# A change to a kernel

A Trainium2 kernel in raw Bass. Each change is traced through the code before it is run; then its result is given, and at the end why.

## The inputs

From the reference program:

~~~python
kernel_name = 'mk_flamingo_gated_d1_seqx_r4_f23f47'
~~~

The reference program's inputs, by name, type and shape:

~~~text
x: float32 [32, 112, 256]
ctx_1024: float32 [32, 375, 256]
g_xattn: float32 [1]
g_ffn: float32 [1]
L0_xattn_Wq: float32 [256, 256]
L0_xattn_bq: float32 [256]
L0_xattn_Wk: float32 [256, 256]
L0_xattn_bk: float32 [256]
L0_xattn_Wv: float32 [256, 256]
L0_xattn_bv: float32 [256]
L0_xattn_Wo: float32 [256, 256]
L0_xattn_bo: float32 [256]
L0_ffn_r1_w: float32 [128, 262]
L0_ffn_r1_b: float32 [128]
L0_ffn_r2_w: float32 [32, 128]
L0_ffn_w_up: float32 [32, 1024, 256]
L0_ffn_w_down: float32 [32, 256, 512]
L0_ffn_a_up: float32 [16, 256, 256]
L0_ffn_a_down: float32 [16, 256, 128]
~~~

## The kernel

This version passes the check below. Parts that the changes do not touch are left out, as marked.

~~~python
from contextlib import ExitStack
import numpy as np
import concourse.bass as bass
from concourse import mybir
F32 = mybir.dt.float32
BF16 = mybir.dt.bfloat16
I32 = mybir.dt.int32
ALU = mybir.AluOpType
ACT = mybir.ActivationFunctionType
X = mybir.AxisListType.X
NB, T, C = 32, 112, 256
NH, DH = 16, 16
WINDOW = 128
assert T <= WINDOW
GB = 4
NG = NB // GB
NT = GB * T
HU = 4
NU = NH // HU
GU = GB * NU
NE, NGRP, INTER, AINTER = 32, 16, 512, 128
# ... lines 22 to 24 left out
assert GB * QR == 128
TOKENS = NB * T
CAP = int(1.25 * TOKENS / NE)
HC = CAP // 2
ROW = C + NE
FIND = 8
FINDS = -(-CAP // FIND)
PAD = FIND * FINDS
HALF = PAD // 2
WAKE = 8
assert HALF % FIND == 0 and HC <= HALF
NCH, CHB = 4, NB // 4
GROUP_OF = (4, 4, 8, 16)
LISTS = len(GROUP_OF)
FIRST_OF = [sum(GROUP_OF[:g]) for g in range(LISTS + 1)]
assert FIRST_OF[LISTS] == NE
# ... lines 41 to 53 left out
LIST_AT = [(at, g, STARTED[g] + n) for g, steps in LIST_STEPS.items() for n, at in enumerate(steps)]
assert all(STARTED[g] + len(steps) >= LIST_PARTS for g, steps in LIST_STEPS.items())
DIGITS, DBITS, ROUNDS, CANDS = 3, 10, 5, 3
# ... lines 57 to 62 left out
KE = INTER // 128
KD = KE + 1
WE_COLS = 2 * 2 * INTER + KE * C
# ... lines 66 to 69 left out
for _name, _n in (("ident", 128), ("cos", T), ("sin", T), ("causal", T), ("parity", 2),
                  ("rev", NE), ("chunk", 128), ("seek", PAD), ("spare", 2), ("share", 1)):
    TAB[_name] = slice(_at, _at + _n)
# ... lines 73 to 94 left out
BOUND_COLS = (CANDS + 1) * ROUNDS + CANDS + 1
# ... lines 96 to 104 left out
for _n in LAYOUTS:
    LAY[_n] = (slice(LAY_COLS, LAY_COLS + _n), slice(LAY_COLS + _n, LAY_COLS + _n + 1))
# ... lines 107 to 132 left out
def wait(eng, sem, value):
    if not (isinstance(value, int) and value <= 0):
        eng.wait_ge(sem, value)
# ... lines 136 to 140 left out
class Chain:
# ... lines 142 to 148 left out
            then(self.eng)
    def enter(self, trip, per_trip):
        self.outer = self.base + self.n
        self.base, self.n, self.per_trip = self.outer + trip * per_trip, 0, per_trip
    def leave(self, trips):
        assert self.n == self.per_trip, (self.sem, self.n, self.per_trip)
        self.base, self.n = self.outer + trips * self.per_trip, 0
FRONT = [(0, "K", 0), (2, "K", 1), (3, "V", 0), (4, "X", 0), (5, "X", 1), (6, "Q", 0), (8, "Q", 1), (11, "V", 1)]
FRONT_FIRST = [(0, "K", 0), (1, "K", 1), (2, "V", 0), (4, "X", 0), (5, "X", 1), (6, "Q", 0), (7, "Q", 1), (9, "V", 1)]
ROTATE_FIRST = (0, 1, 6, 7)
WARM_FIRST = {("X", 1): 3, ("V", 1): 14}
LN1_FIRST, BIAS_FIRST = 0, 8
OUT = [(NU * b + 9, "O", b) for b in range(GB)]
ROUTE = [(GU + 10, "T", 0), (GU + 11, "T", 1), (GU + 14, "S", 0), (GU + 15, "H", 0)]
HIDDEN = ROUTE[-1][0] - GU
KINDS = (FRONT, OUT, ROUTE)
FIRST = (0, 0, 1)
STEPS = GU
TURN, WEIGH, DENOM, SUMS, ATT = 2, 5, 6, 7, 8
ROTATE = (1, 5, 7, 9)
EMPTIED = (0, 2)
LN1_STATS, LN1_APPLY = 0, 2
LN1_SECOND = (2, 3)
LN2_STATS, LN2_APPLY = 4, 8
XF_STATS = {10: ("mean", "min"), 12: ("max", "zeros")}
SIZES = 9
LOGITS = {1: (0, 1), 3: (2, 3), 7: (4, 5), 20: (6,)}
EARLY_ROWS = (slice(0, 16), slice(16, 24), slice(24, 28))
SHIFTED, RAISED = (3, 7, 22), (4, 8, 22)
PARTS = 9
CHOOSE = {5: ((0, 0), (0, 1)), 7: ((0, 2),), 9: ((0, 3), (0, 4)), 13: ((0, 5),), 15: ((0, 6), (1, 0), (1, 1)),
          16: ((0, 7), (0, 8)), 18: ((1, 2),), 19: ((1, 3),), 20: ((1, 4),), 22: ((1, 5), (1, 6)),
          29: ((1, 7), (1, 8)), 30: tuple((2, part) for part in range(PARTS))}
HIDDEN_ROWS, HIDDEN_BANK = 11, 1
TABLES = 13
SETUP = 2
def at_step(s, lag, front, own, prev):
    found = []
    for kind, items in enumerate(KINDS):
        items = FRONT_FIRST if kind == 0 and not own else items
        for n, (when, what, j) in enumerate(items):
            when += lag
            if kind == 0:
                assert when < STEPS
                hit, back = front and when == s, -1
            else:
                hit, back = (own and when == s, 0) if when < STEPS else (prev and when - STEPS == s, 1)
            if hit:
                found.append((kind, back, what, j, n))
    return found
def unit_at(s, lag, own, prev):
    u = s - lag
    return [(0, u)] if u >= 0 and own and u < GU else [(1, u + GU)] if u < 0 and prev else []
BS, BO, BM = (0, 1, 2, 3), 4, (5, 6, 7)
BANKS_FIRST = {("K", 0): BM[0], ("K", 1): BM[1], ("V", 0): BM[2], ("X", 0): BS[2], ("X", 1): BS[3],
               ("Q", 0): BM[0], ("Q", 1): BM[1], ("V", 1): BO}
def head_of(k, j):
    return 8 * (j // 2) + 2 * k + j % 2
POOL_LINKS, DVE_LINKS = 22, 20
def signal(eng, ins, sem, value):
    ins.then_inc(sem, 1)
    eng.wait_ge(sem, value)
def build(nc, d):
    ctx = ExitStack()
    with ctx:
        program(nc, d, ctx)
def program(nc, d, ctx):
    def sb(name, shape, dt=F32):
        return ctx.enter_context(nc.sbuf_tensor(name, shape, dt))
    def sem(name):
        return ctx.enter_context(nc.semaphore(name))
# ... lines 220 to 223 left out
    we = [[sb(f"we{s}{j}", [128, WE_COLS]) for j in range(2)] for s in range(2)]
# ... lines 225 to 235 left out
    pairs = [ctx.enter_context(nc.psum_tensor(f"pair{i}", [128, 2, 512], F32)) for i in range(2)]
    banks = [pairs[i // 2][:, i % 2, :] for i in range(4)]
# ... lines 238 to 241 left out
    def take(parts, shape, dt=F32):
        n = int(np.prod(shape))
        words = n if dt in (F32, I32) else (n + 1) // 2
        a = arena[:, used[0]:used[0] + words]
        used[0] += words
        assert used[0] <= ARENA, used[0]
        a = a if dt == F32 else a.bitcast(dt)
        names = "abcd"[:len(shape)]
        if len(shape) > 1:
            a = a.rearrange(f"p ({' '.join(names)}) -> p {' '.join(names)}", **dict(zip(names, shape)))
        return a[0:parts]
    wq, wk, wv = (take(128, [2, C]) for _ in range(3))
    ctxt = [take(128, [2, NT]) for _ in range(2)]
    xin = take(T, [GB, C])
    xn = take(T, [GB, C])
    xnt = take(128, [2, NT])
    proj = [take(128, [NT]) for _ in range(2)]
    prot = [take(128, [NT]) for _ in range(2)]
    assert NG % 2 == 0
    qt = [take(128, [2, NT])]
    kt = [take(128, [2, NT])]
    free_early = used[0]
    qt.append(take(128, [2, NT]))
    kt.append(take(128, [2, NT]))
    wo = take(128, [2, C])
    bqk = take(128, [4])
    bvb, gbo = take(T, [C]), take(T, [C])
    r1t, r1s = take(128, [2, HID]), take(128, [GB, HID])
    r1b = take(128, [1])
    identb, causalb = take(T, [T], BF16), take(T, [T], BF16)
    half_pow = take(T, [8])
    mv1, mv2, mv3 = (take(T, [GB, 2]) for _ in range(3))
    rs1, rs2, tmp4 = (take(T, [GB]) for _ in range(3))
    bns = take(T, [GB, 6])
    kz = [take(128, [2, 2, T]) for _ in range(2)]
    vx = [take(T, [GB * NH // 2, 4, DH]) for _ in range(2)]
# ... lines 278 to 284 stand in the diff
    xf = take(T, [GB, C])
    st = take(T, [GB, QR])
    xft = we[1][0][:, 0:2 * NT].rearrange("p (c t) -> p c t", c=2)
    stt = we[1][0][:, 2 * NT:2 * NT + T]
    pcos = [we[1][1][:, i * NT:(i + 1) * NT] for i in range(2)]
    warm = we[1][0][0:T, 0:NT // 2]
    size = we[1][0][0:T, 3 * NT:3 * NT + GB * C].rearrange("p (b c) -> p b c", b=GB)
    used[0] = 0
    prb, w0, w1 = (take(T, [NB, NE]) for _ in range(3))
    top8, key8 = (take(T, [NB, 8]) for _ in range(2))
    sc = take(T, [CHB, NCH, NE])
    sc_flat = sc.rearrange("p j c e -> p (j c e)")
    col = [take(T, [NB]) for _ in range(4)]
    assert used[0] <= free_early
    se = take(128, [CHB * T])
    digit_bits = [take(128, [CHB * T], I32) for _ in range(DIGITS)]
    digit = [take(128, [CHB * T], F16) for _ in range(DIGITS)]
    live = [digit[0]] + [take(128, [CHB * T], F16) for _ in range(DIGITS - 1)]
    over = take(128, [CHB * T], F16)
    junk = [take(128, [CHB * T], F16) for _ in range(CANDS)]
    reached, scalar_cand = take(128, [CANDS + 1]), take(128, [2])
    cnt = take(128, [4], F16)
    found = take(128, [DIGITS])
    lay = take(128, [LAY_COLS])
# ... lines 309 to 314 left out
    at = [take(128, [PAD], I32).bitcast(mybir.dt.uint32) for _ in range(LISTS)]
# ... lines 316 to 340 left out
    s_proj, s_rot, s_rope, s_kz, s_v = (sem(n) for n in ("proj_ready", "rotated", "roped", "kz_ready", "v_ready"))
    s_s, s_mx, s_exp, s_ptr = sem("scores_ready"), sem("max_ready"), sem("exp_ready"), sem("probs_turned")
    s_pte = [sem("prt_even"), sem("prt_odd")]
    s_pv, s_rden, s_rdx, s_rt, s_rdent, s_att, s_x1 = (sem(n) for n in (
        "pv_done", "rden_ready", "rden_spread", "rden_turned", "rden_kept", "att_ready", "x1_ready"))
    s_ln2, s_rs2, s_mv3, s_st, s_xout, s_xfc = (sem(n) for n in (
        "ln2_stats", "rstd2", "xf_stats", "stats_ready", "x1_stored", "xf_kept"))
    s_mean, s_size, s_zc = sem("xf_mean"), sem("xf_sizes"), sem("zeros_counted")
    s_xft, s_ln2a = sem("xft_ready"), sem("xf_ready")
    s_dve, s_pool = sem("vector_chain"), sem("pool_chain")
    x_rows = d["x"].rearrange("(n p) c -> p n c", p=T)
    o_rows = d["out"][0:TOKENS, :].rearrange("(n p) c -> p n c", p=T)
    t_rows = d["rows"][0:TOKENS, :].rearrange("(n p) c -> p n c", p=T)
    block = ctx.enter_context(nc.Block())
    plain = Plain(sem("waits_carried"))
    GV = {}
    for s, per in ((s_mv1, 1), (s_rs1, 1), (s_xn, 1), (s_xb, 1), (s_xnt, 2), (s_proj, 4), (s_rot, 4),
                   (s_rope, 4), (s_kz, GB), (s_v, 2), (s_s, GU), (s_mx, GU // 2), (s_exp, GU), (s_ptr, GU),
                   (s_pte[0], GU // 2), (s_pte[1], GU // 2), (s_pv, GU // 2), (s_att, GB),
                   (s_rden, GB), (s_rdx, GB), (s_rt, GB), (s_rdent, GB), (s_x1, GB), (s_ln2, 1), (s_ln2a, 1), (s_mean, 1), (s_size, 1), (s_zc, 1), (s_rs2, 1), (s_mv3, 1), (s_st, 1),
                   (s_xft, 3), (s_xout, 16), (s_xfc, 16)):
        GV[s] = per * NG
    GV[s_xfc] += 1
    for kind in range(3):
        GV[s_m[kind]] = NG * len(KINDS[kind])
        GV[s_mf[kind]] = FIRST[kind] + NG * len(KINDS[kind])
    def attention_done(eng):
        for s, v in GV.items():
            eng.wait_ge(s, v)
    def rows_stored(eng):
        for s in (s_xout, s_xfc):
            eng.wait_ge(s, GV[s])
    def groups(eng_fori, body, chain=None, per_trip=0):
        body(-1, 1, True, False, False)
        body(0, 0, True, True, False)
        with eng_fori(0, (NG - 2) // 2) as i:
            if chain:
# ... lines 378 to 384 left out
    def keep_warm(times, weights, data, bank=BS[0]):
        for _ in range(times):
            nc.tensor.matmul(banks[bank][0:T, 0:NT], weights, data, start=True, stop=True)
# ... lines 388 to 393 left out
    def load_expert(e, j):
        for i in range(PIECES):
            cols = slice(i * PIECE, (i + 1) * PIECE)
            nc.sync.dma_start(we[j // 2][j % 2][:, cols], d["w_experts"][e][:, cols]).then_inc(w_sem[j], 16)
# ... lines 398 to 415 left out
    assert EARLY_ROWS[-1].stop == EARLY
    LATE = slice(EARLY, NB)
    def bound_at(r):
        at = r * (CANDS + 1) + CANDS
        return srt[:, at:at + 1]
    def ahead(r, first, n):
        at = BOUND_COLS + 4 * r + first
        return srt[:, at:at + n]
    def routing_scalar(act):
        def shifted_exp(rows, count):
            act.wait_ge(s_sub, count)
            nc.scalar.activation(w0[:, rows, :], w0[:, rows, :], ACT.Exp).then_inc(s_e, 1)
        shifted_exp(LATE, len(EARLY_ROWS) + 1)
        rows_stored(act)
        for h in range(2):
            act.wait_ge(s_set, h + 1)
            nc.scalar.copy(se[:, h * GB * T:(h + 1) * GB * T], banks[2 + h][:, 0:GB * T]).then_inc(s_kept, 1)
# ... lines 433 to 442 left out
        for g in range(1, LISTS):
            nc.scalar.copy(kept[g], list_bank(g)).then_inc(s_second, 1)
    def logits(pe, rows, bank, start=0):
        for b in range(rows.start, rows.stop):
            pe.wait_ge(s_mf[2], FIRST[2] + len(ROUTE) * (b // GB + 1))
            at = start + (b - rows.start) * NE
            last = nc.tensor.matmul(banks[bank][0:T, at:at + NE], hpre[:, b * T:(b + 1) * T], r2t[:],
                                    start=True, stop=True)
        last.then_inc(s_lg, 1)
    def routing_tensor(pe):
# ... lines 453 to 484 left out
        for h in range(2):
            if h == 1:
                pe.wait_ge(s_wake, 1)
                keep_warm(3, ident[0:T, 0:T], tab[0:T, 0:NT])
# ... lines 489 to 498 left out
        nc.tensor.matmul(out, ways[:, WAY["before"][n], :], counts[:, g, 1:3], start=True, stop=False)
# ... lines 500 to 502 left out
    def shift_logits(dve, link, rows, bank, count, start=0):
        n = rows.stop - rows.start
        dve.wait_ge(s_lg, count)
        lg = banks[bank][0:T, start:start + n * NE].rearrange("p (b e) -> p b e", e=NE)
        link(nc.vector.tensor_reduce(col[0][:, rows], lg, X, ALU.max))
        link(nc.vector.tensor_tensor(w0[:, rows, :], lg, over_e(col[0][:, rows]), ALU.subtract))
        dve.sem_inc(s_sub, 1)
    def choose(dve, link, rows, part, count):
        n = rows.stop - rows.start
        c = [a[:, rows] for a in col]
        p, u, v = (a[:, rows, :] for a in (prb, w0, w1))
        second = lambda a: over_e(a[:, rows, 1])
# ... lines 515 to 518 left out
        elif part == 1:
            link(nc.vector.tensor_tensor(p, u, over_e(c[2]), ALU.mult))
        elif part in (2, 6):
            values, out = (prb, top8) if part == 2 else (w0, key8)
            for b in range(rows.start, rows.stop):
# ... lines 524 to 527 left out
        elif part == 4:
            link(nc.vector.scalar_tensor_tensor(u, v, 0.0, over_b(tab[0:T, TAB["rev"]], n), ALU.is_ge, ALU.mult))
# ... lines 530 to 533 left out
        elif part == 8:
            for b in range(rows.start, rows.stop, min(n, CHB)):
                at = slice(b, b + min(n, CHB))
                first = b % CHB
                last = nc.vector.tensor_tensor(sc[:, first:first + min(n, CHB), b // CHB, :], prb[:, at, :], w1[:, at, :],
                                               ALU.mult)
            link(last)
    def token_weights(link, part):
# ... lines 542 to 545 left out
        elif part == 2:
            link(nc.vector.tensor_scalar(col[3], col[3], gates[0:T, 2:3], None, ALU.mult))
        else:
            chunk = part - 3
            at = slice(chunk * CHB, (chunk + 1) * CHB)
            nc.vector.tensor_tensor(wts[:, at, :], sc[:, :, chunk, :], over_e(col[3][:, at]), ALU.mult).then_inc(s_wts, 1)
    def search_setup(link):
# ... lines 553 to 556 left out
        nc.vector.tensor_scalar(half, tab[:, TAB["chunk"]], 0.5, None, ALU.mult)
# ... lines 558 to 560 left out
    def routing_vector(dve, link):
# ... lines 562 to 566 left out
        def take_digit(k, h):
            half_of = slice(h * GB * T, (h + 1) * GB * T)
# ... lines 569 to 571 left out
        def to_float(k, h):
            half_of = slice(h * GB * T, (h + 1) * GB * T)
            link(nc.vector.tensor_scalar(digit[k][:, half_of], digit_bits[k][:, half_of], 1.0, None, ALU.add))
        def beside(n):
            if n == 2 * ROUNDS:
                link(nc.vector.tensor_tensor(low[1], found[:, 0:1], found[:, 1:2], ALU.add))
                link(nc.vector.tensor_scalar(low[0], low[1], 2.5, NOWHERE, ALU.is_lt, ALU.mult))
# ... lines 579 to 591 left out
        for k in range(DIGITS):
            if k:
                top = found[:, k - 1:k]
                link(nc.vector.tensor_scalar(over, live[k - 1], top, 1.0, ALU.subtract, ALU.min))
                link(nc.vector.tensor_scalar(over, over, -1.0, ABOVE, ALU.max, ALU.mult))
# ... lines 597 to 601 left out
            for r in range(ROUNDS):
# ... lines 603 to 611 left out
                signal(dve, nc.vector.scalar_tensor_tensor(reached, banks[4][:, 0:CANDS + 1], 0.0,
                                                           srt[:, r * (CANDS + 1):(r + 1) * (CANDS + 1)],
                                                           ALU.is_ge, ALU.mult, accum_out=bound_at(r + 1)),
                       s_cand, (ROUNDS + 1) * k + r + 2)
            if k < DIGITS - 1:
                link(nc.vector.tensor_scalar(found[:, k:k + 1], bound_at(ROUNDS), -1.0, None, ALU.mult))
        nc.vector.tensor_scalar(bound[:, 0:1], bound_at(ROUNDS), -1.0, None, ALU.mult)
        link(nc.vector.scalar_tensor_tensor(low[1], bound_at(ROUNDS), -1.5, low[0], ALU.is_gt, ALU.mult))
# ... lines 620 to 629 left out
        for i in range(FINDS):
            last = find(0, i)
            if (i + 1) * FIND == HALF:
                link(last)
                list_rows(dve, link, 0, slice(0, HALF))
# ... lines 635 to 640 left out
        list_rows(dve, link, 0, slice(HALF, PAD))
# ... lines 642 to 645 left out
    def list_part(dve, link, g, part, digits=None, sums=None):
# ... lines 647 to 661 left out
        elif part == 3:
            nc.vector.tensor_tensor(pg, pg, gt, ALU.mult)
            link(nc.vector.tensor_tensor(pe_, pe_, eq, ALU.mult))
# ... lines 665 to 669 left out
        elif part == RANKS + FINDS:
            list_rows(dve, link, g, slice(0, PAD))
    def find(g, i):
        end = LT[g] + (i + 1) * FIND
        return nc.vector.max_index(at[g][:, i * FIND:(i + 1) * FIND], place[g][:, end - FIND:end], place[g][:, 0:end])
    def list_rows(dve, link, g, some):
        row = row_id[g][:, some]
        link(nc.vector.scalar_tensor_tensor(row, at[g][:, some], lay[:, LAY[GROUP_OF[g]][1]], shift[:, some], ALU.add, ALU.subtract))
        link(nc.vector.scalar_tensor_tensor(row, at[g][:, some], float(LT[g]), row, ALU.is_lt, ALU.mult))
        dve.sem_inc(s_found, 1)
    def list_slots(dve, g, h, rows):
        dve.wait_ge(s_placed, h + 1 if g == 0 else 2 * g + 2)
        return nc.vector.tensor_scalar(slot_row[:, h, FIRST_OF[g]:FIRST_OF[g + 1]], rows, tab[0:HC, TAB["spare"]][:, h:h + 1], None,
# ... lines 683 to 695 left out
    def experts_pool(pool):
# ... lines 697 to 699 left out
        def fetch(e, h):
            nc.gpsimd.indirect_dma_start(xr[e % 4][:, h, :], None, d["rows"], bass.IndirectOffsetOnAxis(
# ... lines 702 to 727 left out
    def experts_scalar(act):
        def rows_turned(e, j):
            act.wait_ge(s_xrt, e + 1)
            nc.scalar.copy(xet[j % 2].rearrange("p c t -> p (c t)"), banks[4][:, 0:2 * CAP]).then_inc(s_xet, 1)
        def expert(e, j, last):
# ... lines 733 to 741 left out
            nc.scalar.copy(yt[j % 2].rearrange("p o t -> p (o t)"), banks[5][:, 0:2 * CAP]).then_inc(s_yts, 1)
# ... lines 743 to 750 left out
    def experts_vector(dve, link):
        def turned(e, j, halves=False):
            dve.wait_ge(s_yw, e + 1)
            wait(dve, s_added, 32 * (e - 1))
            for h in range(2):
                last = nc.vector.tensor_scalar(yr[j % 2][:, h, :], banks[7][0:HC, h * C:(h + 1) * C],
                                               xr[j][:, h, bass.ds(C + e, 1)], None, ALU.mult)
                if halves or h == 1:
                    last.then_inc(s_yr, 1)
        def expert(e, j, first, listing=False):
            for k in range(KD):
# ... lines 762 to 765 left out
                signal(dve, nc.vector.scalar_tensor_tensor(gs[m % 2], th[m % 2], 1.0, banks[m % 4][:, 0:CAP],
                                                           ALU.add, ALU.mult), s_gs, n + 1)
                if k == 0:
                    wait(dve, s_yt, e - 1)
                if k < KE:
                    nc.vector.tensor_tensor(hh[j % 2][:, k, :], gs[m % 2], banks[m % 4][:, CAP:2 * CAP],
                                            ALU.mult).then_inc(s_hh, 1)
                else:
                    nc.vector.scalar_tensor_tensor(hh[j % 2][:, k, :], gs[m % 2], SCALE,
                                                   banks[m % 4][:, CAP:2 * CAP], ALU.mult,
                                                   ALU.mult).then_inc(s_hh, 1)
# ... lines 777 to 790 left out
    def experts_tensor(pe):
# ... lines 792 to 799 left out
        def up(e, j, k):
            n, m = KD * e + k, KD * j + k
            wait(pe, s_hh, n - 3)
            w, width, at = (we[j // 2][j % 2], INTER, k * 128) if k < KE else (wa[j // 2], AINTER, 0)
            for part in range(2):
                for c in range(2):
                    col0 = c * 2 * width + part * width + at
# ... lines 807 to 809 left out
        def down(e, j, k):
# ... lines 811 to 813 left out
            w, col0 = (we[j // 2][j % 2], 4 * INTER + k * C) if k < KE else (wa[j // 2], 4 * AINTER)
# ... lines 815 to 860 left out
        keep_warm(1, ident[0:T, 0:T], tab[0:T, 0:NT])
        list_bases(pe, 1, banks[7][:, 0:2])
        keep_warm(3, ident[0:T, 0:T], tab[0:T, 0:NT])
# ... lines 864 to 871 left out
    def _(sp):
# ... lines 873 to 878 left out
        def fill_slots():
            sp.wait_ge(s_filled, 1)
            nc.sync.dma_start(d["rows"][TOKENS:TOKENS + CAP, :].rearrange("(s p) c -> p s c", p=HC),
# ... lines 882 to 884 left out
        def group(g, par, front, own, prev, _=1):
# ... lines 886 to 918 left out
    def _(pool):
# ... lines 920 to 937 left out
        def rope(n, par, z):
            wait(pool, s_rot, 4 * n + z + 1)
            link(nc.gpsimd.tensor_tensor(prot[z % 2].rearrange("p (b t) -> p b t", b=GB),
                                         prot[z % 2].rearrange("p (b t) -> p b t", b=GB),
                                         tab[:, TAB["sin"]].unsqueeze(1).to_broadcast([128, GB, T]), ALU.mult))
# ... lines 943 to 945 left out
            else:
                wait(pool, s_s, GU * (n - 1))
                dst = qt[par][:, z - 2, :]
            signal(pool, nc.gpsimd.tensor_tensor(dst, pcos[z % 2], prot[z % 2], ALU.add), s_rope, 4 * n + z + 1)
        def spread(n, par, b):
            if b == 0:
                wait(pool, s_rope, 4 * n + 2)
            wait(pool, s_s, GU * n + NU * (b - 1))
            signal(pool, nc.gpsimd.tensor_tensor(
                kz[b % 2], kt[par][:, :, b * T:(b + 1) * T].unsqueeze(2).to_broadcast([128, 2, 2, T]),
                tab[:, TAB["parity"]].unsqueeze(1).unsqueeze(3).to_broadcast([128, 2, 2, T]),
                ALU.mult), s_kz, GB * n + b + 1)
# ... lines 958 to 962 left out
        def router_stats(r):
            wait(pool, s_mean, r + 1)
            plain(pool)
            link(nc.gpsimd.tensor_scalar(tmp4, mv3[:, :, 1], float(C) / (C - 1), None, ALU.mult))
            pool.wait_ge(s_stz, 1)
            link(nc.gpsimd.tensor_tensor(st[:, :, 1], tmp4, half_pow[:, 4:8], ALU.pow))
            link(nc.gpsimd.tensor_tensor(tmp4, mv3[:, :, 0], mv3[:, :, 0], ALU.mult))
            link(nc.gpsimd.tensor_tensor(tmp4, tmp4, mv3[:, :, 1], ALU.add), plain)
            link(nc.gpsimd.tensor_scalar(tmp4, tmp4, float(C), None, ALU.mult))
            signal(pool, nc.gpsimd.tensor_tensor(st[:, :, 4], tmp4, half_pow[:, 4:8], ALU.pow), s_st, r + 1)
        def group(g, par, front, own, prev, _=1):
# ... lines 974 to 1002 left out
    def _(act):
# ... lines 1004 to 1013 left out
        def item(q, par, kind, what, j, n, first, tail):
# ... lines 1015 to 1018 left out
            if what == "X":
                if j == 0:
                    wait(act, s_proj, 4 * q)
                nc.scalar.copy(xnt[:, :, 2 * j * T:2 * (j + 1) * T],
# ... lines 1023 to 1025 left out
            elif what in "KQ":
                z = j + (2 if what == "Q" else 0)
                wait(act, s_rot, 4 * q + z - 1)
                nc.scalar.activation(proj[z % 2], src[:, 0:NT], ACT.Identity, bias=bqk[:, z:z + 1],
# ... lines 1030 to 1032 left out
            elif what == "T":
                nc.scalar.copy(xft[:, :, 2 * j * T:2 * (j + 1) * T],
# ... lines 1035 to 1038 left out
                nc.scalar.activation(stt, src[:, 0:T], ACT.Copy, scale=tab[:, TAB["share"]]).then_inc(s_xft, 1)
                act.wait_ge(s_xft, 3 * q + 3)
                act.sem_inc(s_mf[kind], 1)
            elif what == "H":
                act.wait_ge(s_fo, 16 * 2)
                nc.scalar.activation(hpre[:, bass.ds(q * NT, NT)], src[:, 0:NT], ACT.Gelu,
                                     bias=r1b[:, 0:1]).then_inc(s_mf[kind], 1)
                if tail:
                    nc.scalar.activation(spare[:, 1:2], gates[:, 2:3], ACT.Exp)
        def items(g, par, s, front, own, prev, early):
            for kind, back, what, j, n in at_step(s, 0, front, own, prev):
                if what not in "VO" and (what in "XTS" and s % 2 == 0) == early and not (own and (what, j) == ("K", 0)):
                    item(g - back, (par + back) % 2, kind, what, j, n, front and not own, not front and not own)
            for kind, back, what, j, n in at_step(s, 1, front, own, prev) if own and early else ():
                if (what, j) == ("K", 0):
                    item(g - back, (par + back) % 2, kind, what, j, n, False, False)
        def group(g, par, front, own, prev, _=1):
            for s in range(STEPS):
                for back, u in unit_at(s, TURN, own, prev):
                    if u % 2 == 1:
                        wait(act, s_ptr, GU * (g - back) + u + 1)
                        wait(act, s_pv, GU // 2 * (g - back) + u // 2 - 1)
                        nc.scalar.copy(prt[u % 4].rearrange("p a b -> p (a b)"),
                                       banks[BS[u % 4]][0:T, 0:HU * T]).then_inc(s_pte[1], 1)
                items(g, par, s, front, own, prev, True)
                if own:
                    wait(act, s_mx, GU // 2 * g + s // 2 + 1)
                    wait(act, s_ptr, GU * g + s - 1)
                    b, k = s // NU, s % NU
                    if k == 0:
                        wait(act, s_rden, GB * g + b - 1)
                    for j in range(HU):
                        h = head_of(k, j)
                        last = nc.scalar.activation(pr[s % 2][:, j, :], banks[BS[s % 4]][0:T, j * T:(j + 1) * T],
                                                    ACT.Exp, bias=nmx[s // 2 % 2][:, s % 2, j:j + 1],
                                                    accum_out=den[b % 2][:, h:h + 1])
                    last.then_inc(s_exp, 1)
                for back, u in unit_at(s, DENOM, own, prev):
                    if u % NU == 0:
                        wait(act, s_rden, GB * (g - back) + u // NU + 1)
                        nc.scalar.copy(rdenx.rearrange("p (h d) -> p h d", h=NH),
                                       rden.unsqueeze(2).to_broadcast([T, NH, DH])).then_inc(s_rdx, 1)
                for back, u in unit_at(s, SUMS, own, prev):
                    if u % NU == 0:
                        wait(act, s_rt, GB * (g - back) + u // NU + 1)
                        wait(act, s_att, GB * (g - back) + u // NU)
                        nc.scalar.copy(rdent.rearrange("p c t -> p (c t)"),
                                       banks[BO][:, 2 * T:4 * T]).then_inc(s_rdent, 1)
# ... lines 1087 to 1092 left out
                if not front and step in RAISED:
                    h = RAISED.index(step)
                    act.wait_ge(s_sub, h + 1)
                    rows = EARLY_ROWS[h]
                    nc.scalar.activation(w0[:, rows, :], w0[:, rows, :], ACT.Exp).then_inc(s_e, 1)
# ... lines 1098 to 1103 left out
    def _(dve):
        link = Chain(dve, s_dve)
        nc.vector.memset(warm, 1.0).then_inc(s_setup, 1)
        for par in range(2):
# ... lines 1108 to 1118 left out
        def ln1_apply(n):
            wait(dve, s_rs1, n + 1)
            wait(dve, s_xnt, 2 * n)
            for b in range(GB):
                last = nc.vector.tensor_scalar(xn[:, b, :], xin[:, b, :], mv1[:, b, 0:1], rs1[:, b:b + 1],
                                               ALU.subtract, ALU.mult)
            signal(dve, last, s_xn, n + 1)
        def rotate(n, z):
# ... lines 1127 to 1131 left out
            nc.vector.tensor_tensor(pcos[z % 2].rearrange("p (b t) -> p b t", b=GB),
                                    proj[z % 2].rearrange("p (b t) -> p b t", b=GB),
                                    tab[:, TAB["cos"]].unsqueeze(1).to_broadcast([128, GB, T]),
                                    ALU.mult).then_inc(s_rot, 1)
        def rotate_first(z, some):
            n = some.stop - some.start
            cols = slice(some.start * T, some.stop * T)
            dve.wait_ge(s_proj, z + 1)
            dve.wait_ge(s_rope, z - 1)
            nc.vector.stream_shuffle(prot[z % 2][:, cols], proj[z % 2][:, cols],
                                     mask=[i + DH // 2 if i % DH < DH // 2 else i - DH // 2 for i in range(32)])
            by_batch = lambda a: a[:, cols].rearrange("p (b t) -> p b t", b=n)
            each = lambda name: tab[:, TAB[name]].unsqueeze(1).to_broadcast([128, n, T])
            link(nc.vector.tensor_tensor(by_batch(pcos[z % 2]), by_batch(proj[z % 2]), each("cos"), ALU.mult))
            if some.stop == GB:
                dve.sem_inc(s_rot, 1)
            link(nc.vector.tensor_tensor(by_batch(prot[z % 2]), by_batch(prot[z % 2]), each("sin"), ALU.mult))
            last = nc.vector.tensor_tensor(qt[0][:, z - 2, cols], pcos[z % 2][:, cols], prot[z % 2][:, cols], ALU.add)
            last.then_inc(s_rope if some.stop == GB else s_q0, 1)
        def values(q, par, j, kind, n, bank):
            wait(dve, s_m[kind], len(KINDS[kind]) * q + n + 1)
            wait(dve, s_pv, GU // 2 * (q - 1))
            for b in range(2):
                last = nc.vector.tensor_tensor(
                    vx[par][:, (2 * j + b) * (NH // 2):(2 * j + b + 1) * (NH // 2), 0:4:3, :],
                    bank[0:T, b * C:(b + 1) * C].rearrange("p (h two d) -> p h two d", two=2, d=DH),
                    bvb.rearrange("p (h two d) -> p h two d", two=2, d=DH), ALU.add)
            last.then_inc(s_v, 1)
            dve.wait_ge(s_v, 2 * q + j + 1)
            dve.sem_inc(s_mf[kind], 1)
        def residual(q, par, b, kind, n):
            wait(dve, s_m[kind], len(KINDS[kind]) * q + n + 1)
            wait(dve, s_xb, q + 1)
            signal(dve, nc.vector.scalar_tensor_tensor(x1[par][:, b, :], banks[BM[kind]][0:T, 0:C], gates[0:T, 0:1],
                                                       x1[par][:, b, :], ALU.mult, ALU.add),
                   s_x1, GB * q + b + 1)
            dve.sem_inc(s_mf[kind], 1)
        def residual_stats(q, par, b):
            if b == GB - 2:
                for i in range(GB - 1):
# ... lines 1172 to 1180 left out
        def ln2_apply(r, par):
            wait(dve, s_rs2, r + 1)
            wait(dve, s_xfc, 1 + 16 * r)
            for b in range(GB):
                last = nc.vector.tensor_scalar(xf[:, b, :], x1[par][:, b, :], mv2[:, b, 0:1], rs2[:, b:b + 1],
                                               ALU.subtract, ALU.mult)
# ... lines 1187 to 1197 left out
                nc.vector.tensor_copy(st[:, :, 0], mv3[:, :, 0])
            elif part == "min":
                link(nc.vector.tensor_reduce(st[:, :, 2], xf, X, ALU.min))
            elif part == "max":
                link(nc.vector.tensor_reduce(st[:, :, 3], xf, X, ALU.max))
                dve.sem_inc(s_mv3, 1)
            else:
                wait(dve, s_size, r + 1)
                for b in range(GB):
                    last = nc.vector.tensor_scalar(size[:, b, :], size[:, b, :], 1e-6, None, ALU.is_lt, ALU.add,
                                                   accum_out=st[:, b, 5:6])
                last.then_inc(s_zc, 1)
        def group(g, par, front, own, prev, _=1):
            for s in range(STEPS):
                for back, u in unit_at(s, DENOM, own, prev):
                    if u % NU == 0:
                        wait(dve, s_exp, GU * (g - back) + u + NU)
                        nc.vector.reciprocal(rden, den[u // NU % 2]).then_inc(s_rden, 1)
                for back, u in unit_at(s, ATT, own, prev):
                    if u % NU == 0:
                        wait(dve, s_rdent, GB * (g - back) + u // NU + 1)
                        wait(dve, s_pv, GU // 2 * (g - back) + (u + NU) // 2)
                        nc.vector.tensor_tensor(attt.rearrange("p c t -> p (c t)"), banks[BO][:, 0:2 * T],
                                                rdent.rearrange("p c t -> p (c t)"), ALU.mult).then_inc(s_att, 1)
                if own and s % 2 == 0:
                    wait(dve, s_s, GU * g + s + 2)
                    nc.vector.tensor_reduce(nmx[s // 2 % 2], pairs[s // 2 % 2][0:T, :, 0:HU * T].rearrange(
                        "p u (h k) -> p u h k", h=HU), X, ALU.max, negate=True).then_inc(s_mx, 1)
                for back, u in unit_at(s, TURN, own, prev):
                    if u % 2 == 0:
                        wait(dve, s_ptr, GU * (g - back) + u + 1)
                        wait(dve, s_pv, GU // 2 * (g - back) + u // 2 - 1)
                        nc.vector.tensor_copy(prt[u % 4].rearrange("p a b -> p (a b)"),
                                              banks[BS[u % 4]][0:T, 0:HU * T]).then_inc(s_pte[0], 1)
                for lag in range(2):
                    for kind, back, what, j, n in at_step(s, EMPTIED[lag], front, own, prev):
                        if what == "V" and j == lag:
                            if not own and j == 0:
                                dve.wait_ge(s_const, 16 * 7)
                            values(g - back, (par + back) % 2, j, kind, n, banks[BM[0] if own else BANKS_FIRST[what, j]])
                for kind, back, what, j, n in at_step(s, 1, front, own, prev):
                    if what == "O":
                        residual(g - back, (par + back) % 2, j, kind, n)
                        if j == GB - 1:
                            residual_stats(g - back, (par + back) % 2, j)
                if prev and s == LN2_STATS:
                    residual_stats(g - 1, 1 - par, GB - 2)
                if front and own and s == (LN1_STATS if prev else LN1_SECOND[0]):
                    ln1_stats(g + 1)
                if prev and s == LN2_APPLY:
                    ln2_apply(g - 1, 1 - par)
# ... lines 1249 to 1255 left out
                if front and s in rotates:
# ... lines 1257 to 1259 left out
                    else:
                        rotate_first(z, slice(0, 1))
                if front and not own and s == BIAS_FIRST:
                    dve.wait_ge(s_bo, 16)
                    nc.vector.tensor_scalar(gbo, gbo, gates[0:T, 0:1], None, ALU.mult).then_inc(s_gate, 1)
                if own and not prev and s < 2:
                    rotate_first(2 + s, slice(1, GB))
                if own and not front:
                    if s == SHIFTED[0]:
                        for done, value in ((s_v, 2 * NG), (s_proj, 4 * NG), (s_rope, 4 * NG), (s_xb, NG),
                                            (s_xnt, 2 * NG), (s_kz, GB * g + 1), (s_s, GU * g)):
                            dve.wait_ge(done, value)
                step = s if own else s + STEPS
                if not front and step in SHIFTED:
                    h = SHIFTED.index(step)
                    rows = EARLY_ROWS[h]
                    shift_logits(dve, link, rows, BM[0], rows.stop // GB, rows.start // GB % GB * GB * NE)
# ... lines 1277 to 1283 left out
        nc.vector.tensor_scalar(gates[:, 2:3], gates[:, 1:2], 0.5, None, ALU.mult).then_inc(s_setup, 1)
        dve.wait_ge(s_bqk, 16)
        nc.vector.tensor_scalar(bqk[:, 2:4], bqk[:, 2:4], DH ** -0.5, None, ALU.mult).then_inc(s_gate, 1)
# ... lines 1287 to 1293 left out
    def _(pe):
        def hidden_rows(out):
            for c in range(2):
                nc.tensor.matmul(out[:, 0:NT], r1t[:, c, :], xft[:, c, :], start=(c == 0), stop=False)
        def item(q, par, loads, kind, what, j, n, first, tail, between):
# ... lines 1299 to 1303 left out
            if what in "XT":
                rows = xn if what == "X" else xf
# ... lines 1306 to 1309 left out
                for c in range(2):
                    for h in range(2):
                        last = nc.tensor.transpose(out[:, (2 * c + h) * T:(2 * c + h + 1) * T],
                                                   rows[:, 2 * j + h, c * 128:(c + 1) * 128], ident[0:T, 0:T])
            elif what in "KQ":
# ... lines 1315 to 1319 left out
                for c in range(2):
                    last = nc.tensor.matmul(out[:, 0:NT], w[:, c, j * 128:(j + 1) * 128], src[:, c, :],
                                            start=(c == 0), stop=(c == 1))
            elif what == "O":
                wait(pe, s_att, GB * q + j + 1)
                for c in range(2):
                    last = nc.tensor.matmul(out[0:T, 0:C], attt[:, c, :], wo[:, c, :],
# ... lines 1327 to 1349 left out
        def scores(g, par, s, prev):
            b, k = s // NU, s % NU
            if s == 0 and not prev:
                pe.wait_ge(s_q0, 2)
            elif s == (0 if prev else NU):
# ... lines 1355 to 1357 left out
            for i in range(2):
                wait(pe, s_pte[i], GU // 2 * g + s // 2 - 1)
                nc.tensor.matmul(banks[BS[(s + i) % 4]][0:T, 0:HU * T], identb,
                                 causalb.unsqueeze(1).to_broadcast([T, HU, T]), start=True, stop=False)
            for t in range(2):
                for i in range(2):
                    rows = slice(32 * (k + i), 32 * (k + i) + 32)
                    last = nc.tensor.matmul(banks[BS[(s + i) % 4]][0:T, 2 * t * T:2 * (t + 1) * T],
                                            qt[par][rows, t, b * T:(b + 1) * T], kz[b % 2][rows, t, :, :],
                                            start=False, stop=(t == 1))
                    if t == 1:
                        last.then_inc(s_s, 1)
        def turn(q, u):
            wait(pe, s_exp, GU * q + u + 1)
            for j in range(HU):
                last = nc.tensor.transpose(banks[BS[u % 4]][0:T, j * T:(j + 1) * T], pr[u % 2][:, j, :],
                                           ident[0:T, 0:T])
            last.then_inc(s_ptr, 1)
        def weigh(q, par, u):
            b, k = u // NU, u % NU
            if u == 0:
                wait(pe, s_v, 2 * (q + 1))
            if k == 0:
                wait(pe, s_att, GB * q + b)
            for i in range(2):
                wait(pe, s_pte[i], GU // 2 * q + u // 2 + 1)
            for j in range(HU):
                for i in range(2):
                    h = head_of(k + i, j)
                    rows = slice(32 * (k + i), 32 * (k + i) + 32)
                    last = nc.tensor.matmul(
                        banks[BO][rows, j // 2 * T:(j // 2 + 1) * T],
                        vx[par][:, b * (NH // 2) + h // 2, 2 * (j % 2):2 * (j % 2) + 2, :].rearrange("p a d -> p (a d)"),
                        prt[(u + i) % 4][:, j, :], start=(j % 2 == 0), stop=(j % 2 == 1))
            last.then_inc(s_pv, 1)
        def turn_sums(q, b):
            wait(pe, s_rdx, GB * q + b + 1)
            for c in range(2):
                last = nc.tensor.transpose(banks[BO][:, (2 + c) * T:(3 + c) * T], rdenx[:, c * 128:(c + 1) * 128],
                                           ident[0:T, 0:T])
            last.then_inc(s_rt, 1)
        def sums(g, own, prev, s):
            for back, u in unit_at(s, SUMS, own, prev):
                if u % NU == 0:
                    turn_sums(g - back, u // NU)
        def early_logits(early):
            if early == 0:
                pe.wait_ge(s_mf[0], len(FRONT) * NG)
            elif early == GB:
                pe.wait_ge(s_sub, 1)
            elif early == NG - 2:
                pe.wait_ge(s_sub, 2)
            logits(pe, slice(early * GB, (early + 1) * GB), BM[0], early % GB * GB * NE)
        def group(g, par, front, own, prev, loads=1):
            for s in range(STEPS):
                if own and s % 2 == 0:
                    scores(g, par, s, prev)
                for back, u in unit_at(s, TURN, own, prev):
                    turn(g - back, u)
                for back, u in unit_at(s, WEIGH, own, prev):
                    if u % 2 == 0:
                        weigh(g - back, (par + back) % 2, u)
                for kind, back, what, j, n in at_step(s, 0, front, own, prev):
                    if front and not own and j == 0 and what in "XQV":
                        if what == "X":
                            pe.wait_ge(s_tab, 16)
                        elif what == "Q":
                            pe.wait_ge(s_wq, 16)
                        else:
                            pe.wait_ge(s_wv, 16)
                    item(g - back, (par + back) % 2, loads, kind, what, j, n, front and not own, not front and not own,
                         lambda: sums(g, own, prev, s))
                    if front and not own and what == "V" and j == 1:
                        pe.wait_ge(s_const, 16 * 7)
                        pe.wait_ge(s_setup, 6)
                    if not own and not prev:
                        keep_warm(WARM_FIRST.get((what, j), 0), ones_like[:, 0:T], ones_like)
                if not front and own:
                    for early in LOGITS.get(s, ()):
                        early_logits(early)
                if s != HIDDEN or not prev:
                    sums(g, own, prev, s)
                if not front and not own:
                    for early in LOGITS.get(s + STEPS, ()):
                        early_logits(early)
                    if s == HIDDEN_ROWS:
                        pe.wait_ge(s_xft, 3 * (NG - 1) + 2)
                        pe.wait_ge(s_pte[HIDDEN_BANK], GU // 2 * NG)
                        hidden_rows(banks[BS[HIDDEN_BANK]])
                if not own and prev and s in IDLE:
                    keep_warm(IDLE[s], identb, causalb.unsqueeze(1).to_broadcast([T, HU, T]))
# ... lines 1449 to 1456 left out
def kernel(**inputs):
# ... lines 1458 to 1466 left out
    ctx_t = a["ctx_1024"][:, :T].transpose(2, 0, 1).reshape(2, 128, NG, NT).transpose(2, 1, 0, 3)
# ... lines 1468 to 1487 left out
    d["rows"] = nc.dram_tensor("rows", (TOKENS + CAP, ROW), F32).ap()
# ... lines 1489 to 1491 left out
~~~

## The check

Each version is built for the chip and then run in the instruction-level simulator with its race detector on. The run must end, and the outputs must be finite and agree with the reference within bounds. A version can fail by a data race, a semaphore race, a deadlock, NaN or inf, wrong values, a read of memory that it has not written, or a refusal by the build. The simulator fills memory that was never written with NaN and refuses most reads of bytes that still belong to an earlier tile. The race detector takes semaphore waits and drains, with what follows from them, as order. Queue order serves between TensorE's matmuls and transposes, except in the row-tile case below; on another engine it does not order a compute instruction's write after an earlier compute instruction's read, whatever the distance. It also counts as data races, when nothing orders them, two engines on one PSUM bank and 32-partition quadrant, reads included; two matmuls from different row tiles of one tiling mode into one bank and quadrant; and two Pool instructions in which different Q7 cores both read or both write the same 16 partitions, the cores being counted from each operand's start partition. A wait on an engine's compute instruction covers its earlier compute instructions. Most reads of SBUF or PSUM bytes last written under another tensor's name are refused, padding included.

## Change 1, to the kernel above

~~~diff
--- before.py
+++ after.py
@@ -278,7 +278,7 @@
     nmx = [take(T, [2, HU]) for _ in range(2)]
     pr = [take(T, [HU, T]) for _ in range(2)]
     prt = [take(T, [HU, T]) for _ in range(4)]
-    den = [take(T, [NH]) for _ in range(2)]
+    den = [pairs[0][0:T, i, HU * T:HU * T + NH] for i in range(2)]
     rden, rdenx = take(T, [NH]), take(T, [C])
     rdent, attt = take(128, [2, T]), take(128, [2, T])
     x1 = [take(T, [GB, C]) for _ in range(2)]
~~~

### Trace

1. The diff has one hunk. `den`, two SBUF arena tiles of `[T, NH]`, becomes two views of the PSUM tensor `pair0`: `den[i] = pairs[0][0:T, i, HU * T:HU * T + NH]`. It touches bank 0 (`den[0]`) and bank 1 (`den[1]`), partitions 0 to 111, and the arena offsets of what is taken after it up to the next `used[0] = 0`. No semaphore changes.

2. Shapes: T = 112, HU = 4, NH = 16, so the columns are 448 to 463 of a 512-column fp32 bank. The integer index `i` leaves a `[112, 16]` view, and `pairs` is created before line 281. The arena shrinks by 32 words, so no space is at risk.

3. Are the operands legal? The writer is `nc.scalar.activation(..., accum_out=den[b % 2][:, h:h + 1])`, an fp32 write by ScalarE. The reader is `nc.vector.reciprocal(rden, den[u // NU % 2])`, one PSUM input on VectorE, fp32. The Trainium skill's PSUM page lets both engines access PSUM with 4-byte types, and GpSimd is not shown touching `den`. No printed line makes this a build refusal.

4. Does another writer overwrite columns 448 to 463? Scores and the causal mask write `0:HU * T`, that is 0 to 447. `turn` writes up to 4 * 112 = 448. `keep_warm` writes `0:NT` with NT = 4 * 112 = 448. The `start=True` flag clears bits over the bank, not data. The sums therefore survive as bytes, and each of the 16 columns is written by the exps of units 4b to 4b+3 (heads from `head_of`) before the reciprocal, which waits for `s_exp` at `u + NU`. Values and initialisation hold.

5. The remaining question is the bank itself. Banks 0 and 1 are also `BS[0]` and `BS[1]`, the score banks that PE, ACT and DVE pass to each other by unit. Previously the exp of unit s touched only bank s%4 in PSUM. Now it also touches bank (s // 4) % 2.

6. First group, by hand (g = 0, own, no prev). ACT at s = 0: b = 0, reads bank 0 and writes `den[0]` in bank 0, then `s_exp` = 1. ACT at s = 1: waits `s_mx >= 1` (already met at s = 0, one reduction serves two units) and `wait(act, s_ptr, GU * g + s - 1)`, value 0, which is no wait. It reads bank 1 and writes `den[0]`, bank 0.

7. PE in step 2 runs `turn(0, 0)`: `wait(pe, s_exp, GU * q + u + 1)` needs `s_exp >= 1`, which is the exp of unit 0 only. It transposes into `banks[BS[0]]`, partitions 0 to 111. The four activations of unit 1 write bank 0 in those same partitions. Does anything order the two? PE asks for 1, while unit 1 would signal 2. ACT's wait on `s_ptr` is 0 and does not see the turn. `scores` at s = 2 uses banks 2 and 3, and its printed waits on `s_pte` are at 0; lines 1355 to 1357 are left out, but stand in the branch for s = NU when there is no prev. So PE writing bank 0 and ACT writing bank 0 are unordered.

8. A second pair: ACT at s = 2 waits `s_ptr >= 1` and writes `den[0]` in bank 0. DVE at s = 2, u = 0, waits `s_ptr >= 1` and runs `tensor_copy(prt[0], banks[BS[0]]...)`, reading bank 0. Both are released by the same increment, and neither waits for the other.

9. A middle block repeats it: at s = 5, b = 1, the accumulator write goes to `den[1]`, bank 1. At s = 6, b = 1, it is again bank 1, while PE turns unit 5 into bank 1 after `s_exp >= 6`, the exp of unit 5 only. ACT at s = 6 waits for `s_ptr >= 5`, the turn of unit 4. The conflict is in every block, the last one included, where b = 3 writes bank 1 during units 12 to 15.

10. Do disjoint columns excuse it? The PSUM page says that different addresses in one bank and 32-partition quadrant still collide, and that guards must go by bank and quadrant. The check likewise counts two engines on one bank and quadrant as a data race. Columns 448 to 463 against 0 to 447 do not separate them.

11. Ranking: the unordered bank sharing in step 7 arises in the first group's second unit, and the missing wait is there on any schedule. Values, space and operand rules gave nothing earlier, leaving a small doubt over an accumulator output placed in PSUM. The forecast is a data race by PSUM bank conflict.

Verdict before the run: it fails with a data race (chance of passing: 4 in 100).

### Result

The version failed with a data race.

~~~text
PsumBankConflict: PSUM bank conflict (core 0): Activation WRITE(pair0) and the earlier PE WRITE(pair0) both use PSUM bank 0, partitions 0-31, and nothing orders them: the earlier instruction is PE instruction #71 and engine Activation is only synchronized with PE instructions through #61.
Prior Instruction I-4984 :  PE Matmult out=[dt.float32@pair0_set+336:[[1024, 112], [1, 112]]] in=[dt.float32@tab_set:[[773, 112], [1, 112]], dt.float32@arena_set+18969:[[25440, 112], [1, 112]]] start_tensor_calc=True stop_tensor_calc=True is_transpose=True tile_size=(128, 128) tile_position=(0, 0)  update:S[probs_turned]++1
Current Instruction I-1410 : ACT Activation wait:S[max_ready]>=1 out=[dt.float32@arena_set+19081:[[25440, 112], [1, 112]], dt.float32@pair0_set+450:[[1024, 112], [1, 1]]] in=[dt.float32@pair0_set+512:[[1024, 112], [1, 112]], dt.float32@arena_set+18621:[[25440, 112], [1, 1]], 1, 0] func=ActivationFunctionType.Exp 
~~~

## Trying a fix

Step 7 found it: the prior write, pair0_set+336, is unit 0's last transpose; the current one, pair0_set+450 reading pair0_set+512, is unit 1's head 2. Each sum needs its unit's own bank, read by that bank's sole evacuator; DVE therefore takes odd copies too, which also cures step 8.

~~~diff
--- before.py
+++ after.py
@@ -279,6 +279,6 @@
     pr = [take(T, [HU, T]) for _ in range(2)]
     prt = [take(T, [HU, T]) for _ in range(4)]
-    den = [pairs[0][0:T, i, HU * T:HU * T + NH] for i in range(2)]
-    rden, rdenx = take(T, [NH]), take(T, [C])
+    den = [banks[k][0:T, HU * T:HU * T + HU] for k in range(NU)]
+    rden, rdenx = [take(T, [NH]) for _ in range(2)], take(T, [C])
     rdent, attt = take(128, [2, T]), take(128, [2, T])
     x1 = [take(T, [GB, C]) for _ in range(2)]
@@ -1055,10 +1055,4 @@
         def group(g, par, front, own, prev, _=1):
             for s in range(STEPS):
-                for back, u in unit_at(s, TURN, own, prev):
-                    if u % 2 == 1:
-                        wait(act, s_ptr, GU * (g - back) + u + 1)
-                        wait(act, s_pv, GU // 2 * (g - back) + u // 2 - 1)
-                        nc.scalar.copy(prt[u % 4].rearrange("p a b -> p (a b)"),
-                                       banks[BS[u % 4]][0:T, 0:HU * T]).then_inc(s_pte[1], 1)
                 items(g, par, s, front, own, prev, True)
                 if own:
@@ -1069,8 +1063,7 @@
                         wait(act, s_rden, GB * g + b - 1)
                     for j in range(HU):
-                        h = head_of(k, j)
                         last = nc.scalar.activation(pr[s % 2][:, j, :], banks[BS[s % 4]][0:T, j * T:(j + 1) * T],
                                                     ACT.Exp, bias=nmx[s // 2 % 2][:, s % 2, j:j + 1],
-                                                    accum_out=den[b % 2][:, h:h + 1])
+                                                    accum_out=den[k][:, j:j + 1])
                     last.then_inc(s_exp, 1)
                 for back, u in unit_at(s, DENOM, own, prev):
@@ -1078,5 +1071,5 @@
                         wait(act, s_rden, GB * (g - back) + u // NU + 1)
                         nc.scalar.copy(rdenx.rearrange("p (h d) -> p h d", h=NH),
-                                       rden.unsqueeze(2).to_broadcast([T, NH, DH])).then_inc(s_rdx, 1)
+                                       rden[u // NU % 2].unsqueeze(2).to_broadcast([T, NH, DH])).then_inc(s_rdx, 1)
                 for back, u in unit_at(s, SUMS, own, prev):
                     if u % NU == 0:
@@ -1210,8 +1203,4 @@
         def group(g, par, front, own, prev, _=1):
             for s in range(STEPS):
-                for back, u in unit_at(s, DENOM, own, prev):
-                    if u % NU == 0:
-                        wait(dve, s_exp, GU * (g - back) + u + NU)
-                        nc.vector.reciprocal(rden, den[u // NU % 2]).then_inc(s_rden, 1)
                 for back, u in unit_at(s, ATT, own, prev):
                     if u % NU == 0:
@@ -1225,9 +1214,12 @@
                         "p u (h k) -> p u h k", h=HU), X, ALU.max, negate=True).then_inc(s_mx, 1)
                 for back, u in unit_at(s, TURN, own, prev):
-                    if u % 2 == 0:
-                        wait(dve, s_ptr, GU * (g - back) + u + 1)
-                        wait(dve, s_pv, GU // 2 * (g - back) + u // 2 - 1)
-                        nc.vector.tensor_copy(prt[u % 4].rearrange("p a b -> p (a b)"),
-                                              banks[BS[u % 4]][0:T, 0:HU * T]).then_inc(s_pte[0], 1)
+                    wait(dve, s_ptr, GU * (g - back) + u + 1)
+                    wait(dve, s_pv, GU // 2 * (g - back) + u // 2 - 1)
+                    heads = rden[u // NU % 2].rearrange("p (h u d) -> p h u d", h=2, d=2)[:, :, u % NU, :]
+                    inverse = nc.vector.reciprocal(heads, den[u % NU].rearrange("p (h d) -> p h d", d=2))
+                    if u % NU == NU - 1:
+                        inverse.then_inc(s_rden, 1)
+                    nc.vector.tensor_copy(prt[u % 4].rearrange("p a b -> p (a b)"),
+                                          banks[BS[u % 4]][0:T, 0:HU * T]).then_inc(s_pte[u % 2], 1)
                 for lag in range(2):
                     for kind, back, what, j, n in at_step(s, EMPTIED[lag], front, own, prev):
~~~

Each exp now touches one bank; the reciprocal follows s_ptr and precedes the copy whose s_pte admits the next scores. Two rden buffers keep an early reciprocal off the tile ACT still reads, and take 16 of the 32 freed words. Counts per group are unchanged. The risks are a left-out use of rden, an order that ACT's odd copies used to supply, and DVE's new odd waits; a pass looks more likely than not. Chance of passing: 77 in 100.

The patched version passed the check.

The pass confirms that the new ordering satisfies the check; the patched version was not run on a chip. It cures the fault and keeps `den` in PSUM: `den[k]` lies in unit k's own score bank, and DVE reads it between the turn and the copy that lets the next scores in. It gives up the copy split between ACT and DVE and 16 freed words. No run tested a hunk alone, the second `rden` buffer included. The plan's wording credits the odd copies with curing step 8, but the copy in that step is an even one, which DVE made already; the pair goes because unit 2's sums no longer lie in bank 0. The odd copies move so that one engine both reads `den` and makes the copy in an odd bank.

## Why change 1 failed

The rule, from the check and the Trainium skill's PSUM page, is that two engines on one PSUM bank and 32-partition quadrant must be ordered, even in disjoint columns. Before the change `den` lay in SBUF, so each exp touched only its own score bank, and the old waits sufficed.

A chip is at risk too. The page reports `PSUM_COLLISION` for TensorE and ScalarE writes that overlap at disjoint columns of a bank and quadrant (one host only), and says that colliding ScalarE writes are mostly dropped.

The trace in hindsight. The forecast was right, and step 7 decided it. One remark there goes beyond the print: it places all of the left-out lines 1355 to 1357 in the branch for s = 4, but the print shows this only for the first of them; the others may stand after it and run at s = 2. The message, which finds nothing that orders the pair, shows that the finding holds either way.

The result settles the doubt kept in step 11 about an accumulator output in PSUM: the build accepted it.

The pairs of steps 8 and 9 (ACT against DVE, and the later blocks) follow from the printed waits but were not reported by the run. The patched version has neither, since each exp writes its sums into the bank whose scores it reads.

To carry over. When a small buffer moves from SBUF into spare columns of a PSUM bank, recheck every engine pair on that bank and quadrant: the old waits need not order the new accesses, and disjoint columns do not separate them.
